# A change to a kernel

A Trainium2 kernel in raw Bass. Each change is traced through the code before it is run; then its result is given, and at the end why.

## The inputs

From the reference program:

~~~python
kernel_name = 'mk_adaln_ffn_d1_seqx_r4_8850f1'
_drawn_inputs = setup_inputs
def setup_inputs(seed: int=0):
    np.random.seed(seed)
    _w = jnp.asarray
    def _rec_inputs():
        import jax
        import jax.numpy as jnp
        _rk = jax.random.key(seed)
        x = -0.000125 + 0.9999 * jax.random.normal(jax.random.fold_in(_rk, 1), (64, 64, 256), jnp.float32)
        _lenS = 64 - jax.random.randint(jax.random.fold_in(_rk, 7), (64,), 0, max(1, 64 // 4) + 1, jnp.int32)
        _lenS2 = 64 - jax.random.randint(jax.random.fold_in(_rk, 8), (64,), 0, max(1, 64 // 4) + 1, jnp.int32)
        itok_B_0_30 = jax.random.randint(jax.random.fold_in(_rk, 11), (64,), 0, 31, jnp.int32)
        return (x, itok_B_0_30)
    x, itok_B_0_30 = _rec_inputs()
    def _L0_cond_setup():
        import jax, jax.numpy as jnp
        import numpy as np
        C, I, O = (32, 256, 256)
        B, T = (64, 128)
        key = jax.random.key(seed)
        kx, kc, kw, kb = jax.random.split(key, 4)
        x = jax.random.normal(kx, (B, T, I), dtype=jnp.float32)
        cat_ids = jax.random.randint(kc, (B,), 0, C)
        W = 0.02 * jax.random.normal(kw, (C, I, O), dtype=jnp.float32)
        b = jnp.zeros((C, O), dtype=jnp.float32)
        return {'x': x, 'cat_ids': cat_ids, 'W': W, 'b': b}
    _L0_cond_all = _L0_cond_setup()
    _L0_cond_in = {k: v for k, v in _L0_cond_all.items() if k in ('W', 'b')}
    del _L0_cond_all
    def _L0_ffn_setup():
        import jax, jax.numpy as jnp
        import numpy as np
        key = jax.random.key(seed)
        k1, k2, k3 = jax.random.split(key, 3)
        B, T, D, E = (4, 512, 256, 8)
        x = jax.random.normal(k1, (B, T, D), dtype=jnp.float32)
        gate_w = jax.random.normal(k2, (E, D), dtype=jnp.float32) * (1.0 / np.sqrt(D))
        bound = float(np.sqrt(6.0 / (D + D)))
        We = jax.random.uniform(k3, (E, D, D), dtype=jnp.float32, minval=-bound, maxval=bound)
        return {'x': x, 'gate_w': gate_w, 'We': We}
    _L0_ffn_all = _L0_ffn_setup()
    _L0_ffn_in = {k: v for k, v in _L0_ffn_all.items() if k in ('gate_w', 'We')}
    del _L0_ffn_all
    return {'x': x, 'itok_B_0_30': itok_B_0_30, 'L0_cond_W': _L0_cond_in['W'], 'L0_cond_b': _L0_cond_in['b'], 'L0_ffn_gate_w': _L0_ffn_in['gate_w'], 'L0_ffn_We': _L0_ffn_in['We']}
def setup_inputs(seed=0):
    import zlib
    import numpy as np
    out = dict(_drawn_inputs(seed))
    spreads = {'L0_cond_b': (0.0, 0.1)}
    factors = {}
    for name, (base, spread) in spreads.items():
        noise = np.random.default_rng([zlib.crc32(name.encode()), seed]).standard_normal(out[name].shape)
        drawn = base * np.exp(spread * noise) if base else spread * noise
        out[name] = jnp.asarray(drawn.astype(out[name].dtype))
    for name, factor in factors.items():
        out[name] = (out[name] * factor).astype(out[name].dtype)
    return out
~~~

## The kernel

This version passes the check below.

~~~python
from contextlib import ExitStack
import concourse.bass as bass
from concourse import mybir
F32 = mybir.dt.float32
F32R = mybir.dt.float32r
I32 = mybir.dt.int32
U32 = mybir.dt.uint32
ALU = mybir.AluOpType
ACT = mybir.ActivationFunctionType
P = 128
RING = 4
def build(nc, x, cat, W, bias, gate, We, out):
    B, T, D = x.shape
    C = W.shape[0]
    E = We.shape[0]
    K = D // P
    BT = P // T
    TILES = B * T // P
    BANKS = E // 2
    M = 2 * D
    assert K * P == D and BT * T == P and TILES % RING == 0 and M == 512
    x_t = x.rearrange("b t d -> (b t) d").rearrange("(n p) d -> n p d", p=P)
    out_t = out.rearrange("b t d -> (b t) d").rearrange("(n p) d -> n p d", p=P)
    ctx = ExitStack()
    with ctx:
        def sb(name, shape, dt=F32):
            return ctx.enter_context(nc.sbuf_tensor(name, shape, dt))
        def pb(name, shape, dt=F32):
            return ctx.enter_context(nc.psum_tensor(name, shape, dt))
        def sem(name):
            return ctx.enter_context(nc.semaphore(name))
        ident = sb("ident", [P, P])
        iota_e = sb("iota_e", [P, E])
        iota_c = sb("iota_c", [C, 1])
        cats = sb("cats", [1, B], I32)
        cats_all = sb("cats_all", [C, B], I32)
        cats_f = sb("cats_f", [C, B])
        onehot_c = sb("onehot_c", [C, B])
        bias_sb = sb("bias_sb", [C, D])
        bias_t = sb("bias_t", [P, K, B])
        gate_sb = sb("gate_sb", [E, D])
        gate_f = sb("gate_f", [P, K, E])
        gate_hl = sb("gate_hl", [P, K, 2, E], F32R)
        we_f = sb("we_f", [P, K, E * D])
        we_hi = sb("we_hi", [P, K, E * D], F32R)
        we_lo = sb("we_lo", [P, K, E * D], F32R)
        x_sb = sb("x_sb", [P, RING, D])
        w_sb = sb("w_sb", [P, RING, BT, K, D])
        w_hi = sb("w_hi", [P, 2, BT, K, D], F32R)
        w_lo = sb("w_lo", [P, 2, BT, K, D], F32R)
        xt = sb("xt", [P, 2, K, BT, 2, T], F32R)
        h_low = sb("h_low", [P, 2, K, BT, T])
        h_bias = sb("h_bias", [P, 2, K, BT, T])
        h_f = sb("h_f", [P, 2, K, BT, T])
        h_hi = sb("h_hi", [P, 2, K, P], F32R)
        h_lo = sb("h_lo", [P, 2, K, P], F32R)
        lg2 = sb("lg2", [P, 2, 2, E])
        lg = sb("lg", [P, 2, E])
        top = sb("top", [P, 2, 8])
        topi = sb("topi", [P, 2, 8], U32)
        topf = sb("topf", [P, 2, 2])
        ex = sb("ex", [P, 2, 1])
        den = sb("den", [P, 2, 1])
        w1 = sb("w1", [P, 2, 1])
        w2 = sb("w2", [P, 2, 1])
        wt1 = sb("wt1", [P, 2, E])
        wt2 = sb("wt2", [P, 2, E])
        wt = sb("wt", [P, 2, E])
        acc = sb("acc", [P, 2, 2, D])
        ps_turn = pb("ps_turn", [P, K, P])
        ps_cond = pb("ps_cond", [P, K, BT, 2, T])
        ps_gate = pb("ps_gate", [P, 512])
        ps_exp = [pb(f"ps_exp{j}", [P, M]) for j in range(BANKS)]
        small_in = sem("small_in")
        x_in = [sem(f"x_in{j}") for j in range(RING)]
        w_in = [sem(f"w_in{j}") for j in range(RING)]
        we_in = [sem(f"we_in{j}") for j in range(BANKS)]
        filled = sem("filled")
        ident_ok = sem("ident_ok")
        catsf_ok = sem("catsf_ok")
        onehot_ok = sem("onehot_ok")
        pre_pe = sem("pre_pe")
        pre_copied = sem("pre_copied")
        gatehi_ok = sem("gatehi_ok")
        gatelo_ok = sem("gatelo_ok")
        wehi_ok = sem("wehi_ok")
        welo_ok = sem("welo_ok")
        turned = sem("turned")
        xhi_ok = sem("xhi_ok")
        xlo_ok = sem("xlo_ok")
        whi_ok = sem("whi_ok")
        wlo_ok = sem("wlo_ok")
        conded = sem("conded")
        hlow_ok = sem("hlow_ok")
        hbias_ok = sem("hbias_ok")
        hf_ok = sem("hf_ok")
        hhi_ok = sem("hhi_ok")
        hlo_ok = sem("hlo_ok")
        gated = sem("gated")
        lg2_ok = sem("lg2_ok")
        lg_ok = sem("lg_ok")
        top_ok = sem("top_ok")
        topi_ok = sem("topi_ok")
        topf_ok = sem("topf_ok")
        ex_ok = sem("ex_ok")
        den_ok = sem("den_ok")
        w1_ok = sem("w1_ok")
        w2_ok = sem("w2_ok")
        wt12_ok = sem("wt12_ok")
        wt_ok = sem("wt_ok")
        banked = sem("banked")
        added = sem("added")
        stored = [sem(f"stored{j}") for j in range(2)]
        block = ctx.enter_context(nc.Block())
        def tiles(eng, step):
            for j in range(RING):
                step(j, j)
            with eng.Fori(1, TILES // RING - 1) as i:
                for j in range(RING):
                    step(i * RING + j, j)
            for j in range(RING):
                step(TILES - RING + j, j)
        def is_past(u, n):
            return not isinstance(u, int) or u >= n
        def is_within(u, n):
            return not isinstance(u, int) or u + n < TILES
        @block.sync
        def _(sp):
            sp.dma_start(cats[:], cat.rearrange("(a b) -> a b", a=1)).then_inc(small_in, 16)
            sp.dma_start(x_sb[:, 0, :], x_t[0]).then_inc(x_in[0], 16)
            sp.dma_start(x_sb[:, 1, :], x_t[1]).then_inc(x_in[1], 16)
            def load_w(u, j):
                for b in range(BT):
                    c = sp.value_load(cats[0:1, bass.ds(u * BT + b, 1)], min_val=0, max_val=C - 1)
                    sp.dma_start(w_sb[:, j, b], W[bass.ds(c, 1)].rearrange("a (k p) o -> p (a k) o", p=P)
                                 ).then_inc(w_in[j], 16)
            sp.wait_ge(small_in, 16 * 4)
            load_w(0, 0)
            load_w(1, 1)
            for n in range(BANKS):
                for e in (2 * n, 2 * n + 1):
                    sp.dma_start(we_f[:, :, e * D:(e + 1) * D], We[e].rearrange("(k p) m -> p k m", p=P)
                                 ).then_inc(we_in[n], 16)
                if n < 2:
                    sp.dma_start(x_sb[:, 2 + n, :], x_t[2 + n]).then_inc(x_in[2 + n], 16)
                    load_w(2 + n, 2 + n)
            def step(u, j):
                if is_within(u, RING):
                    sp.wait_ge(whi_ok, u + 1)
                    sp.wait_ge(wlo_ok, u + 1)
                    load_w(u + RING, j)
                sp.wait_ge(added, (u + 1) * E)
                sp.dma_start(out_t[bass.ds(u, 1)].rearrange("a p d -> p (a d)"), acc[:, j % 2, 1, :]
                             ).then_inc(stored[j % 2], 16)
                if is_within(u, RING):
                    sp.dma_start(x_sb[:, j, :], x_t[bass.ds(u + RING, 1)].rearrange("a p d -> p (a d)")
                                 ).then_inc(x_in[j], 16)
            tiles(sp, step)
            for j in range(2):
                sp.wait_ge(stored[j], 16 * TILES // 2)
        @block.gpsimd
        def _(pool):
            nc.gpsimd.memset(ident[:], 0.0).then_inc(filled, 1)
            nc.gpsimd.iota(iota_e[:], pattern=[[1, E]], base=0, channel_multiplier=0,
                           allow_small_or_imprecise_dtypes=True).then_inc(filled, 1)
            nc.gpsimd.iota(iota_c[:], pattern=[[0, 1]], base=0, channel_multiplier=1,
                           allow_small_or_imprecise_dtypes=True).then_inc(filled, 1)
            pool.wait_ge(filled, 3)
            nc.gpsimd.affine_select(out=ident[:], in_=ident[:], compare_op=ALU.not_equal, fill=1.0, base=0,
                                    pattern=[[-1, P]], channel_multiplier=1).then_inc(ident_ok, 1)
            def split_w(u, j):
                pool.wait_ge(whi_ok, u + 1)
                if is_past(u, 2):
                    pool.wait_ge(conded, u - 1)
                nc.gpsimd.tensor_tensor(w_lo[:, j % 2], w_sb[:, j], w_hi[:, j % 2].bitcast(F32),
                                        ALU.subtract).then_inc(wlo_ok, 1)
            def add_bias(u, j):
                pool.wait_ge(hlow_ok, u + 1)
                if not is_past(u, 1):
                    pool.wait_ge(pre_copied, 2)
                nc.gpsimd.tensor_tensor(h_bias[:, j % 2], h_low[:, j % 2],
                                        bias_t[:, :, bass.ds(u * BT, BT)].unsqueeze(3).to_broadcast([P, K, BT, T]),
                                        ALU.add).then_inc(hbias_ok, 1)
            def split_h(u, j):
                pool.wait_ge(hhi_ok, u + 1)
                if is_past(u, 2):
                    pool.wait_ge(banked, (u - 1) * BANKS)
                nc.gpsimd.tensor_tensor(h_lo[:, j % 2], h_f[:, j % 2].rearrange("p k b t -> p k (b t)"),
                                        h_hi[:, j % 2].bitcast(F32), ALU.subtract).then_inc(hlo_ok, 1)
            split_w(0, 0)
            split_w(1, 1)
            add_bias(0, 0)
            split_h(0, 0)
            def step(u, j):
                if is_within(u, 1):
                    add_bias(u + 1, (j + 1) % RING)
                    split_h(u + 1, (j + 1) % RING)
                if is_within(u, 2):
                    split_w(u + 2, (j + 2) % RING)
            tiles(pool, step)
        @block.scalar
        def _(act):
            act.dma_start(cats_all[:], cat.partition_broadcast(C)).then_inc(small_in, 16)
            act.dma_start(bias_sb[:], bias).then_inc(small_in, 16)
            act.dma_start(gate_sb[:], gate).then_inc(small_in, 16)
            def turn_hi(u, j):
                act.wait_ge(turned, u + 1)
                if is_past(u, 2):
                    act.wait_ge(conded, u - 1)
                nc.scalar.activation(xt[:, j % 2, :, :, 0, :], ps_turn[:].rearrange("p k (b t) -> p k b t", b=BT),
                                     ACT.Copy).then_inc(xhi_ok, 1)
            def w_high(u, j):
                act.wait_ge(w_in[j], (u // RING + 1) * 16 * BT if isinstance(u, int) else (u - j) * (16 * BT // RING) + 16 * BT)
                if is_past(u, 2):
                    act.wait_ge(conded, u - 1)
                    act.wait_ge(wlo_ok, u - 1)
                nc.scalar.activation(w_hi[:, j % 2], w_sb[:, j], ACT.Copy).then_inc(whi_ok, 1)
            def cond_low(u, j):
                act.wait_ge(conded, u + 1)
                if is_past(u, 2):
                    act.wait_ge(hbias_ok, u - 1)
                nc.scalar.activation(h_low[:, j % 2], ps_cond[:, :, :, 1, :], ACT.Copy).then_inc(hlow_ok, 1)
            def h_high(u, j):
                act.wait_ge(hf_ok, u + 1)
                if is_past(u, 2):
                    act.wait_ge(banked, (u - 1) * BANKS)
                    act.wait_ge(hlo_ok, u - 1)
                nc.scalar.activation(h_hi[:, j % 2], h_f[:, j % 2].rearrange("p k b t -> p k (b t)"),
                                     ACT.Copy).then_inc(hhi_ok, 1)
            act.wait_ge(pre_pe, 1)
            nc.scalar.activation(gate_f[:], ps_gate[:, 0:K * E].rearrange("p (k e) -> p k e", k=K),
                                 ACT.Copy).then_inc(pre_copied, 1)
            act.wait_ge(pre_copied, 1)
            nc.scalar.activation(gate_hl[:, :, 0, :], gate_f[:], ACT.Copy).then_inc(gatehi_ok, 1)
            turn_hi(0, 0)
            w_high(0, 0)
            act.wait_ge(pre_pe, 2)
            nc.scalar.activation(bias_t[:], ps_exp[0][:, 0:K * B].rearrange("p (k b) -> p k b", k=K),
                                 ACT.Copy).then_inc(pre_copied, 1)
            turn_hi(1, 1)
            w_high(1, 1)
            cond_low(0, 0)
            h_high(0, 0)
            for n in range(BANKS):
                act.wait_ge(we_in[n], 32)
                nc.scalar.activation(we_hi[:, :, n * M:(n + 1) * M], we_f[:, :, n * M:(n + 1) * M],
                                     ACT.Copy).then_inc(wehi_ok, 1)
            def step(u, j):
                act.wait_ge(gated, u + 1)
                if is_past(u, 2):
                    act.wait_ge(lg_ok, u - 1)
                nc.scalar.activation(lg2[:, j % 2], ps_gate[:, 0:2 * E].rearrange("p (s e) -> p s e", s=2),
                                     ACT.Copy).then_inc(lg2_ok, 1)
                if is_within(u, 1):
                    cond_low(u + 1, (j + 1) % RING)
                act.wait_ge(top_ok, u + 1)
                if is_past(u, 2):
                    act.wait_ge(w2_ok, u - 1)
                nc.scalar.activation(ex[:, j % 2], top[:, j % 2, 0:1], ACT.Exp, bias=top[:, j % 2, 1:2],
                                     scale=-1.0).then_inc(ex_ok, 1)
                if is_within(u, 2):
                    turn_hi(u + 2, (j + 2) % RING)
                if is_within(u, 1):
                    h_high(u + 1, (j + 1) % RING)
                if is_within(u, 2):
                    w_high(u + 2, (j + 2) % RING)
            tiles(act, step)
        @block.vector
        def _(dve):
            dve.wait_ge(small_in, 16 * 4)
            nc.vector.tensor_copy(cats_f[:], cats_all[:]).then_inc(catsf_ok, 1)
            dve.wait_ge(catsf_ok, 1)
            dve.wait_ge(filled, 3)
            nc.vector.tensor_scalar(onehot_c[:], cats_f[:], iota_c[:, 0:1], None, ALU.is_equal).then_inc(onehot_ok, 1)
            dve.wait_ge(gatehi_ok, 1)
            nc.vector.tensor_tensor(gate_hl[:, :, 1, :], gate_f[:], gate_hl[:, :, 0, :].bitcast(F32),
                                    ALU.subtract).then_inc(gatelo_ok, 1)
            def turn_lo(u, j):
                dve.wait_ge(xhi_ok, u + 1)
                nc.vector.tensor_tensor(xt[:, j % 2, :, :, 1, :], ps_turn[:].rearrange("p k (b t) -> p k b t", b=BT),
                                        xt[:, j % 2, :, :, 0, :].bitcast(F32), ALU.subtract).then_inc(xlo_ok, 1)
            def cond_sum(u, j):
                dve.wait_ge(hbias_ok, u + 1)
                if is_past(u, 2):
                    dve.wait_ge(hlo_ok, u - 1)
                nc.vector.tensor_tensor(h_f[:, j % 2], ps_cond[:, :, :, 0, :], h_bias[:, j % 2],
                                        ALU.add).then_inc(hf_ok, 1)
            turn_lo(0, 0)
            turn_lo(1, 1)
            cond_sum(0, 0)
            for n in range(BANKS):
                dve.wait_ge(wehi_ok, n + 1)
                nc.vector.tensor_tensor(we_lo[:, :, n * M:(n + 1) * M], we_f[:, :, n * M:(n + 1) * M],
                                        we_hi[:, :, n * M:(n + 1) * M].bitcast(F32), ALU.subtract).then_inc(welo_ok, 1)
            def step(u, j):
                s = j % 2
                if is_past(u, 2):
                    dve.wait_ge(ex_ok, u - 1)
                dve.wait_ge(lg2_ok, u + 1)
                nc.vector.tensor_tensor(lg[:, s], lg2[:, s, 0], lg2[:, s, 1], ALU.add).then_inc(lg_ok, 1)
                dve.wait_ge(filled, 3)
                dve.wait_ge(lg_ok, u + 1)
                nc.vector.max(top[:, s], lg[:, s]).then_inc(top_ok, 1)
                dve.wait_ge(filled, 3)
                dve.wait_ge(top_ok, u + 1)
                nc.vector.max_index(topi[:, s], top[:, s], lg[:, s]).then_inc(topi_ok, 1)
                dve.wait_ge(topi_ok, u + 1)
                nc.vector.tensor_copy(topf[:, s], topi[:, s, 0:2]).then_inc(topf_ok, 1)
                dve.wait_ge(ex_ok, u + 1)
                nc.vector.tensor_scalar_add(den[:, s], ex[:, s], 1.0).then_inc(den_ok, 1)
                dve.wait_ge(den_ok, u + 1)
                nc.vector.reciprocal(w1[:, s], den[:, s]).then_inc(w1_ok, 1)
                dve.wait_ge(w1_ok, u + 1)
                nc.vector.tensor_tensor(w2[:, s], ex[:, s], w1[:, s], ALU.mult).then_inc(w2_ok, 1)
                dve.wait_ge(w2_ok, u + 1)
                dve.wait_ge(topf_ok, u + 1)
                for wtn, wn, n in ((wt1, w1, 0), (wt2, w2, 1)):
                    nc.vector.tensor_scalar(wtn[:, s], iota_e[:], topf[:, s, n:n + 1], wn[:, s],
                                            ALU.is_equal, ALU.mult).then_inc(wt12_ok, 1)
                dve.wait_ge(wt12_ok, 2 * (u + 1))
                nc.vector.tensor_tensor(wt[:, s], wt1[:, s], wt2[:, s], ALU.add).then_inc(wt_ok, 1)
                dve.wait_ge(wt_ok, u + 1)
                if is_within(u, 1):
                    cond_sum(u + 1, (j + 1) % RING)
                if is_within(u, 2):
                    turn_lo(u + 2, (j + 2) % RING)
                if is_past(u, 2):
                    dve.wait_ge(stored[s], (u - j) * 8 + (j // 2) * 16)
                for e in range(E):
                    if e % 2 == 0:
                        dve.wait_ge(banked, u * BANKS + e // 2 + 1)
                    if e:
                        dve.wait_ge(added, u * E + e)
                    before = x_sb[:, j, :] if e == 0 else acc[:, s, (e + 1) % 2 , :]
                    nc.vector.scalar_tensor_tensor(
                        out=acc[:, s, e % 2, :], in0=ps_exp[e // 2][:, (e % 2) * D:(e % 2 + 1) * D],
                        scalar=wt[:, s, e:e + 1], in1=before, op0=ALU.mult, op1=ALU.add).then_inc(added, 1)
            tiles(dve, step)
        @block.tensor
        def _(pe):
            pe.wait_ge(small_in, 16 * 4)
            pe.wait_ge(ident_ok, 1)
            for k in range(K):
                last = nc.tensor.transpose(ps_gate[:, k * E:(k + 1) * E], gate_sb[:, k * P:(k + 1) * P],
                                           ident[0:E, 0:E])
            last.then_inc(pre_pe, 1)
            pe.wait_ge(onehot_ok, 1)
            for k in range(K):
                last = nc.tensor.matmul(ps_exp[0][:, k * B:(k + 1) * B], bias_sb[:, k * P:(k + 1) * P], onehot_c[:],
                                        start=True, stop=True)
            last.then_inc(pre_pe, 1)
            def turn(u, j):
                pe.wait_ge(x_in[j], (u // RING + 1) * 16 if isinstance(u, int) else (u - j) * (16 // RING) + 16)
                if is_past(u, 1):
                    pe.wait_ge(xlo_ok, u)
                for k in range(K):
                    last = nc.tensor.transpose(ps_turn[:, k, :], x_sb[:, j, k * P:(k + 1) * P], ident[:])
                last.then_inc(turned, 1)
            def cond(u, j):
                s = j % 2
                pe.wait_ge(xlo_ok, u + 1)
                pe.wait_ge(wlo_ok, u + 1)
                if is_past(u, 1):
                    pe.wait_ge(hf_ok, u)
                for b in range(BT):
                    for o in range(K):
                        n = 0
                        for k in range(K):
                            for w in (w_hi, w_lo):
                                n += 1
                                last = nc.tensor.matmul(ps_cond[:, o, b].rearrange("p s t -> p (s t)"),
                                                        w[:, s, b, k, o * P:(o + 1) * P],
                                                        xt[:, s, k, b].rearrange("p s t -> p (s t)"),
                                                        start=(n == 1), stop=(n == 2 * K))
                last.then_inc(conded, 1)
            turn(0, 0)
            turn(1, 1)
            cond(0, 0)
            def step(u, j):
                s = j % 2
                pe.wait_ge(hlo_ok, u + 1)
                if is_past(u, 1):
                    pe.wait_ge(lg2_ok, u)
                else:
                    pe.wait_ge(gatelo_ok, 1)
                    pe.wait_ge(pre_copied, 2)
                n = 0
                for k in range(K):
                    for h in (h_hi, h_lo):
                        n += 1
                        last = nc.tensor.matmul(ps_gate[:, 0:2 * E], h[:, s, k, :],
                                                gate_hl[:, k].rearrange("p s e -> p (s e)"),
                                                start=(n == 1), stop=(n == 2 * K))
                last.then_inc(gated, 1)
                if is_within(u, 1):
                    cond(u + 1, (j + 1) % RING)
                if is_within(u, 2):
                    turn(u + 2, (j + 2) % RING)
                for bank in range(BANKS):
                    if is_past(u, 1):
                        pe.wait_ge(added, (u - 1) * E + 2 * bank + 2)
                    else:
                        pe.wait_ge(welo_ok, bank + 1)
                    cols = slice(bank * M, (bank + 1) * M)
                    n = 0
                    for k in range(K):
                        for h, w in ((h_hi, we_hi), (h_hi, we_lo), (h_lo, we_hi)):
                            n += 1
                            last = nc.tensor.matmul(ps_exp[bank][:], h[:, s, k, :], w[:, k, cols],
                                                    start=(n == 1), stop=(n == 3 * K))
                    last.then_inc(banked, 1)
            tiles(pe, step)
def kernel(x, itok_B_0_30, L0_cond_W, L0_cond_b, L0_ffn_gate_w, L0_ffn_We):
    import numpy as np
    import concourse.bacc as bacc
    from concourse.bass_utils import run_bass_kernel_spmd as run
    nc = bacc.Bacc("TRN2", target_bir_lowering=False, num_devices=1)
    arrays, args = {}, []
    for name, a in (("x", x), ("cat", itok_B_0_30), ("W", L0_cond_W), ("bias", L0_cond_b),
                    ("gate", L0_ffn_gate_w), ("We", L0_ffn_We)):
        a = np.ascontiguousarray(a)
        arrays[name + "_dram"] = a
        args.append(nc.dram_tensor(name + "_dram", a.shape, mybir.dt.from_np(a.dtype), kind="ExternalInput").ap())
    out = nc.dram_tensor("out_dram", x.shape, F32, kind="ExternalOutput").ap()
    build(nc, *args, out)
    r = run(nc, [arrays], core_ids=[0])
    return r.results[0]["out_dram"]
~~~

## The check

Each version is built for the chip and then run in the instruction-level simulator with its race detector on. The run must end, and the outputs must be finite and agree with the reference within bounds. A version can fail by a data race, a semaphore race, a deadlock, NaN or inf, wrong values, a read of memory that it has not written, or a refusal by the build. The simulator fills memory that was never written with NaN and refuses most reads of bytes that still belong to an earlier tile.

## Change 1, to the kernel above

~~~diff
--- before.py
+++ after.py
@@ -46,27 +46,27 @@
         we_lo = sb("we_lo", [P, K, E * D], F32R)
         x_sb = sb("x_sb", [P, RING, D])
         w_sb = sb("w_sb", [P, RING, BT, K, D])
-        w_hi = sb("w_hi", [P, 2, BT, K, D], F32R)
-        w_lo = sb("w_lo", [P, 2, BT, K, D], F32R)
-        xt = sb("xt", [P, 2, K, BT, 2, T], F32R)
-        h_low = sb("h_low", [P, 2, K, BT, T])
-        h_bias = sb("h_bias", [P, 2, K, BT, T])
-        h_f = sb("h_f", [P, 2, K, BT, T])
-        h_hi = sb("h_hi", [P, 2, K, P], F32R)
-        h_lo = sb("h_lo", [P, 2, K, P], F32R)
-        lg2 = sb("lg2", [P, 2, 2, E])
-        lg = sb("lg", [P, 2, E])
-        top = sb("top", [P, 2, 8])
-        topi = sb("topi", [P, 2, 8], U32)
-        topf = sb("topf", [P, 2, 2])
-        ex = sb("ex", [P, 2, 1])
-        den = sb("den", [P, 2, 1])
-        w1 = sb("w1", [P, 2, 1])
-        w2 = sb("w2", [P, 2, 1])
-        wt1 = sb("wt1", [P, 2, E])
-        wt2 = sb("wt2", [P, 2, E])
-        wt = sb("wt", [P, 2, E])
-        acc = sb("acc", [P, 2, 2, D])
+        w_hi = sb("w_hi", [P, RING, BT, K, D], F32R)
+        w_lo = sb("w_lo", [P, RING, BT, K, D], F32R)
+        xt = sb("xt", [P, RING, K, BT, 2, T], F32R)
+        h_low = sb("h_low", [P, RING, K, BT, T])
+        h_bias = sb("h_bias", [P, RING, K, BT, T])
+        h_f = sb("h_f", [P, RING, K, BT, T])
+        h_hi = sb("h_hi", [P, RING, K, P], F32R)
+        h_lo = sb("h_lo", [P, RING, K, P], F32R)
+        lg2 = sb("lg2", [P, RING, 2, E])
+        lg = sb("lg", [P, RING, E])
+        top = sb("top", [P, RING, 8])
+        topi = sb("topi", [P, RING, 8], U32)
+        topf = sb("topf", [P, RING, 2])
+        ex = sb("ex", [P, RING, 1])
+        den = sb("den", [P, RING, 1])
+        w1 = sb("w1", [P, RING, 1])
+        w2 = sb("w2", [P, RING, 1])
+        wt1 = sb("wt1", [P, RING, E])
+        wt2 = sb("wt2", [P, RING, E])
+        wt = sb("wt", [P, RING, E])
+        acc = sb("acc", [P, RING, 2, D])
         ps_turn = pb("ps_turn", [P, K, P])
         ps_cond = pb("ps_cond", [P, K, BT, 2, T])
         ps_gate = pb("ps_gate", [P, 512])
@@ -110,7 +110,7 @@
         wt_ok = sem("wt_ok")
         banked = sem("banked")
         added = sem("added")
-        stored = [sem(f"stored{j}") for j in range(2)]
+        stored = [sem(f"stored{j}") for j in range(RING)]
         block = ctx.enter_context(nc.Block())
         def tiles(eng, step):
             for j in range(RING):
@@ -150,14 +150,14 @@
                     sp.wait_ge(wlo_ok, u + 1)
                     load_w(u + RING, j)
                 sp.wait_ge(added, (u + 1) * E)
-                sp.dma_start(out_t[bass.ds(u, 1)].rearrange("a p d -> p (a d)"), acc[:, j % 2, 1, :]
-                             ).then_inc(stored[j % 2], 16)
+                sp.dma_start(out_t[bass.ds(u, 1)].rearrange("a p d -> p (a d)"), acc[:, j, 1, :]
+                             ).then_inc(stored[j], 16)
                 if is_within(u, RING):
                     sp.dma_start(x_sb[:, j, :], x_t[bass.ds(u + RING, 1)].rearrange("a p d -> p (a d)")
                                  ).then_inc(x_in[j], 16)
             tiles(sp, step)
-            for j in range(2):
-                sp.wait_ge(stored[j], 16 * TILES // 2)
+            for j in range(RING):
+                sp.wait_ge(stored[j], 16 * TILES // RING)
         @block.gpsimd
         def _(pool):
             nc.gpsimd.memset(ident[:], 0.0).then_inc(filled, 1)
@@ -170,33 +170,34 @@
                                     pattern=[[-1, P]], channel_multiplier=1).then_inc(ident_ok, 1)
             def split_w(u, j):
                 pool.wait_ge(whi_ok, u + 1)
-                if is_past(u, 2):
-                    pool.wait_ge(conded, u - 1)
-                nc.gpsimd.tensor_tensor(w_lo[:, j % 2], w_sb[:, j], w_hi[:, j % 2].bitcast(F32),
+                if is_past(u, RING):
+                    pool.wait_ge(conded, u - RING + 1)
+                nc.gpsimd.tensor_tensor(w_lo[:, j], w_sb[:, j], w_hi[:, j].bitcast(F32),
                                         ALU.subtract).then_inc(wlo_ok, 1)
             def add_bias(u, j):
                 pool.wait_ge(hlow_ok, u + 1)
                 if not is_past(u, 1):
                     pool.wait_ge(pre_copied, 2)
-                nc.gpsimd.tensor_tensor(h_bias[:, j % 2], h_low[:, j % 2],
+                nc.gpsimd.tensor_tensor(h_bias[:, j], h_low[:, j],
                                         bias_t[:, :, bass.ds(u * BT, BT)].unsqueeze(3).to_broadcast([P, K, BT, T]),
                                         ALU.add).then_inc(hbias_ok, 1)
             def split_h(u, j):
                 pool.wait_ge(hhi_ok, u + 1)
-                if is_past(u, 2):
-                    pool.wait_ge(banked, (u - 1) * BANKS)
-                nc.gpsimd.tensor_tensor(h_lo[:, j % 2], h_f[:, j % 2].rearrange("p k b t -> p k (b t)"),
-                                        h_hi[:, j % 2].bitcast(F32), ALU.subtract).then_inc(hlo_ok, 1)
-            split_w(0, 0)
-            split_w(1, 1)
-            add_bias(0, 0)
-            split_h(0, 0)
+                if is_past(u, RING):
+                    pool.wait_ge(banked, (u - RING + 1) * BANKS)
+                nc.gpsimd.tensor_tensor(h_lo[:, j], h_f[:, j].rearrange("p k b t -> p k (b t)"),
+                                        h_hi[:, j].bitcast(F32), ALU.subtract).then_inc(hlo_ok, 1)
+            for n in range(3):
+                split_w(n, n)
+            for n in range(2):
+                add_bias(n, n)
+                split_h(n, n)
             def step(u, j):
-                if is_within(u, 1):
-                    add_bias(u + 1, (j + 1) % RING)
-                    split_h(u + 1, (j + 1) % RING)
                 if is_within(u, 2):
-                    split_w(u + 2, (j + 2) % RING)
+                    add_bias(u + 2, (j + 2) % RING)
+                    split_h(u + 2, (j + 2) % RING)
+                if is_within(u, 3):
+                    split_w(u + 3, (j + 3) % RING)
             tiles(pool, step)
         @block.scalar
         def _(act):
@@ -205,65 +206,81 @@
             act.dma_start(gate_sb[:], gate).then_inc(small_in, 16)
             def turn_hi(u, j):
                 act.wait_ge(turned, u + 1)
-                if is_past(u, 2):
-                    act.wait_ge(conded, u - 1)
-                nc.scalar.activation(xt[:, j % 2, :, :, 0, :], ps_turn[:].rearrange("p k (b t) -> p k b t", b=BT),
+                if is_past(u, RING):
+                    act.wait_ge(conded, u - RING + 1)
+                nc.scalar.activation(xt[:, j, :, :, 0, :], ps_turn[:].rearrange("p k (b t) -> p k b t", b=BT),
                                      ACT.Copy).then_inc(xhi_ok, 1)
             def w_high(u, j):
                 act.wait_ge(w_in[j], (u // RING + 1) * 16 * BT if isinstance(u, int) else (u - j) * (16 * BT // RING) + 16 * BT)
-                if is_past(u, 2):
-                    act.wait_ge(conded, u - 1)
-                    act.wait_ge(wlo_ok, u - 1)
-                nc.scalar.activation(w_hi[:, j % 2], w_sb[:, j], ACT.Copy).then_inc(whi_ok, 1)
+                if is_past(u, RING):
+                    act.wait_ge(conded, u - RING + 1)
+                    act.wait_ge(wlo_ok, u - RING + 1)
+                nc.scalar.activation(w_hi[:, j], w_sb[:, j], ACT.Copy).then_inc(whi_ok, 1)
             def cond_low(u, j):
                 act.wait_ge(conded, u + 1)
-                if is_past(u, 2):
-                    act.wait_ge(hbias_ok, u - 1)
-                nc.scalar.activation(h_low[:, j % 2], ps_cond[:, :, :, 1, :], ACT.Copy).then_inc(hlow_ok, 1)
+                if is_past(u, RING):
+                    act.wait_ge(hbias_ok, u - RING + 1)
+                nc.scalar.activation(h_low[:, j], ps_cond[:, :, :, 1, :], ACT.Copy).then_inc(hlow_ok, 1)
             def h_high(u, j):
                 act.wait_ge(hf_ok, u + 1)
-                if is_past(u, 2):
-                    act.wait_ge(banked, (u - 1) * BANKS)
-                    act.wait_ge(hlo_ok, u - 1)
-                nc.scalar.activation(h_hi[:, j % 2], h_f[:, j % 2].rearrange("p k b t -> p k (b t)"),
+                if is_past(u, RING):
+                    act.wait_ge(banked, (u - RING + 1) * BANKS)
+                    act.wait_ge(hlo_ok, u - RING + 1)
+                nc.scalar.activation(h_hi[:, j], h_f[:, j].rearrange("p k b t -> p k (b t)"),
                                      ACT.Copy).then_inc(hhi_ok, 1)
+            def gate_copy(u, j):
+                act.wait_ge(gated, u + 1)
+                if is_past(u, RING):
+                    act.wait_ge(lg_ok, u - RING + 1)
+                nc.scalar.activation(lg2[:, j], ps_gate[:, 0:2 * E].rearrange("p (s e) -> p s e", s=2),
+                                     ACT.Copy).then_inc(lg2_ok, 1)
+            def exp_second(u, j):
+                act.wait_ge(top_ok, u + 1)
+                if is_past(u, RING):
+                    act.wait_ge(w2_ok, u - RING + 1)
+                nc.scalar.activation(ex[:, j], top[:, j, 0:1], ACT.Exp, bias=top[:, j, 1:2],
+                                     scale=-1.0).then_inc(ex_ok, 1)
+            turn_hi(0, 0)
+            w_high(0, 0)
             act.wait_ge(pre_pe, 1)
             nc.scalar.activation(gate_f[:], ps_gate[:, 0:K * E].rearrange("p (k e) -> p k e", k=K),
                                  ACT.Copy).then_inc(pre_copied, 1)
             act.wait_ge(pre_copied, 1)
             nc.scalar.activation(gate_hl[:, :, 0, :], gate_f[:], ACT.Copy).then_inc(gatehi_ok, 1)
-            turn_hi(0, 0)
-            w_high(0, 0)
             act.wait_ge(pre_pe, 2)
             nc.scalar.activation(bias_t[:], ps_exp[0][:, 0:K * B].rearrange("p (k b) -> p k b", k=K),
                                  ACT.Copy).then_inc(pre_copied, 1)
             turn_hi(1, 1)
+            cond_low(0, 0)
             w_high(1, 1)
-            cond_low(0, 0)
             h_high(0, 0)
-            for n in range(BANKS):
+            turn_hi(2, 2)
+            cond_low(1, 1)
+            def we_high(n):
                 act.wait_ge(we_in[n], 32)
                 nc.scalar.activation(we_hi[:, :, n * M:(n + 1) * M], we_f[:, :, n * M:(n + 1) * M],
                                      ACT.Copy).then_inc(wehi_ok, 1)
+            we_high(0)
+            gate_copy(0, 0)
+            we_high(1)
+            exp_second(0, 0)
+            h_high(1, 1)
+            w_high(2, 2)
+            we_high(2)
+            we_high(3)
             def step(u, j):
-                act.wait_ge(gated, u + 1)
-                if is_past(u, 2):
-                    act.wait_ge(lg_ok, u - 1)
-                nc.scalar.activation(lg2[:, j % 2], ps_gate[:, 0:2 * E].rearrange("p (s e) -> p s e", s=2),
-                                     ACT.Copy).then_inc(lg2_ok, 1)
                 if is_within(u, 1):
-                    cond_low(u + 1, (j + 1) % RING)
-                act.wait_ge(top_ok, u + 1)
-                if is_past(u, 2):
-                    act.wait_ge(w2_ok, u - 1)
-                nc.scalar.activation(ex[:, j % 2], top[:, j % 2, 0:1], ACT.Exp, bias=top[:, j % 2, 1:2],
-                                     scale=-1.0).then_inc(ex_ok, 1)
+                    gate_copy(u + 1, (j + 1) % RING)
                 if is_within(u, 2):
-                    turn_hi(u + 2, (j + 2) % RING)
+                    cond_low(u + 2, (j + 2) % RING)
+                if is_within(u, 3):
+                    turn_hi(u + 3, (j + 3) % RING)
                 if is_within(u, 1):
-                    h_high(u + 1, (j + 1) % RING)
+                    exp_second(u + 1, (j + 1) % RING)
                 if is_within(u, 2):
-                    w_high(u + 2, (j + 2) % RING)
+                    h_high(u + 2, (j + 2) % RING)
+                if is_within(u, 3):
+                    w_high(u + 3, (j + 3) % RING)
             tiles(act, step)
         @block.vector
         def _(dve):
@@ -272,83 +289,110 @@
             dve.wait_ge(catsf_ok, 1)
             dve.wait_ge(filled, 3)
             nc.vector.tensor_scalar(onehot_c[:], cats_f[:], iota_c[:, 0:1], None, ALU.is_equal).then_inc(onehot_ok, 1)
+            def turn_lo(u, j):
+                dve.wait_ge(xhi_ok, u + 1)
+                nc.vector.tensor_tensor(xt[:, j, :, :, 1, :], ps_turn[:].rearrange("p k (b t) -> p k b t", b=BT),
+                                        xt[:, j, :, :, 0, :].bitcast(F32), ALU.subtract).then_inc(xlo_ok, 1)
+            def cond_sum(u, j):
+                dve.wait_ge(hbias_ok, u + 1)
+                if is_past(u, RING):
+                    dve.wait_ge(hlo_ok, u - RING + 1)
+                nc.vector.tensor_tensor(h_f[:, j], ps_cond[:, :, :, 0, :], h_bias[:, j],
+                                        ALU.add).then_inc(hf_ok, 1)
+            def logits(u, j):
+                if is_past(u, RING):
+                    dve.wait_ge(ex_ok, u - RING + 1)
+                dve.wait_ge(lg2_ok, u + 1)
+                nc.vector.tensor_tensor(lg[:, j], lg2[:, j, 0], lg2[:, j, 1], ALU.add).then_inc(lg_ok, 1)
+            def top_values(u, j):
+                dve.wait_ge(filled, 3)
+                dve.wait_ge(lg_ok, u + 1)
+                nc.vector.max(top[:, j], lg[:, j]).then_inc(top_ok, 1)
+            def top_experts(u, j):
+                dve.wait_ge(filled, 3)
+                dve.wait_ge(top_ok, u + 1)
+                nc.vector.max_index(topi[:, j], top[:, j], lg[:, j]).then_inc(topi_ok, 1)
+            def top_as_float(u, j):
+                dve.wait_ge(topi_ok, u + 1)
+                nc.vector.tensor_copy(topf[:, j], topi[:, j, 0:2]).then_inc(topf_ok, 1)
+            def denominator(u, j):
+                dve.wait_ge(ex_ok, u + 1)
+                nc.vector.tensor_scalar_add(den[:, j], ex[:, j], 1.0).then_inc(den_ok, 1)
+            def first_weight(u, j):
+                dve.wait_ge(den_ok, u + 1)
+                nc.vector.reciprocal(w1[:, j], den[:, j]).then_inc(w1_ok, 1)
+            def second_weight(u, j):
+                dve.wait_ge(w1_ok, u + 1)
+                nc.vector.tensor_tensor(w2[:, j], ex[:, j], w1[:, j], ALU.mult).then_inc(w2_ok, 1)
+            def spread_weights(u, j):
+                dve.wait_ge(w2_ok, u + 1)
+                dve.wait_ge(topf_ok, u + 1)
+                for wtn, wn, n in ((wt1, w1, 0), (wt2, w2, 1)):
+                    nc.vector.tensor_scalar(wtn[:, j], iota_e[:], topf[:, j, n:n + 1], wn[:, j],
+                                            ALU.is_equal, ALU.mult).then_inc(wt12_ok, 1)
+            def all_weights(u, j):
+                dve.wait_ge(wt12_ok, 2 * (u + 1))
+                nc.vector.tensor_tensor(wt[:, j], wt1[:, j], wt2[:, j], ALU.add).then_inc(wt_ok, 1)
+            def add_expert(u, j, e):
+                if e == 0:
+                    dve.wait_ge(wt_ok, u + 1)
+                    if is_past(u, RING):
+                        dve.wait_ge(stored[j], (u - j) * (16 // RING))
+                if e % 2 == 0:
+                    dve.wait_ge(banked, u * BANKS + e // 2 + 1)
+                if e:
+                    dve.wait_ge(added, u * E + e)
+                before = acc[:, j, (e + 1) % 2, :] if e else x_sb[:, j, :]
+                nc.vector.scalar_tensor_tensor(
+                    out=acc[:, j, e % 2, :], in0=ps_exp[e // 2][:, (e % 2) * D:(e % 2 + 1) * D],
+                    scalar=wt[:, j, e:e + 1], in1=before, op0=ALU.mult, op1=ALU.add).then_inc(added, 1)
+            def we_low(n):
+                dve.wait_ge(wehi_ok, n + 1)
+                nc.vector.tensor_tensor(we_lo[:, :, n * M:(n + 1) * M], we_f[:, :, n * M:(n + 1) * M],
+                                        we_hi[:, :, n * M:(n + 1) * M].bitcast(F32), ALU.subtract).then_inc(welo_ok, 1)
+            turn_lo(0, 0)
             dve.wait_ge(gatehi_ok, 1)
             nc.vector.tensor_tensor(gate_hl[:, :, 1, :], gate_f[:], gate_hl[:, :, 0, :].bitcast(F32),
                                     ALU.subtract).then_inc(gatelo_ok, 1)
-            def turn_lo(u, j):
-                dve.wait_ge(xhi_ok, u + 1)
-                nc.vector.tensor_tensor(xt[:, j % 2, :, :, 1, :], ps_turn[:].rearrange("p k (b t) -> p k b t", b=BT),
-                                        xt[:, j % 2, :, :, 0, :].bitcast(F32), ALU.subtract).then_inc(xlo_ok, 1)
-            def cond_sum(u, j):
-                dve.wait_ge(hbias_ok, u + 1)
-                if is_past(u, 2):
-                    dve.wait_ge(hlo_ok, u - 1)
-                nc.vector.tensor_tensor(h_f[:, j % 2], ps_cond[:, :, :, 0, :], h_bias[:, j % 2],
-                                        ALU.add).then_inc(hf_ok, 1)
-            turn_lo(0, 0)
             turn_lo(1, 1)
             cond_sum(0, 0)
-            for n in range(BANKS):
-                dve.wait_ge(wehi_ok, n + 1)
-                nc.vector.tensor_tensor(we_lo[:, :, n * M:(n + 1) * M], we_f[:, :, n * M:(n + 1) * M],
-                                        we_hi[:, :, n * M:(n + 1) * M].bitcast(F32), ALU.subtract).then_inc(welo_ok, 1)
+            turn_lo(2, 2)
+            cond_sum(1, 1)
+            we_low(0)
+            for part in (logits, top_values, top_experts, top_as_float):
+                part(0, 0)
+            we_low(1)
+            for part in (denominator, first_weight, second_weight, spread_weights, all_weights):
+                part(0, 0)
+            we_low(2)
+            we_low(3)
             def step(u, j):
-                s = j % 2
-                if is_past(u, 2):
-                    dve.wait_ge(ex_ok, u - 1)
-                dve.wait_ge(lg2_ok, u + 1)
-                nc.vector.tensor_tensor(lg[:, s], lg2[:, s, 0], lg2[:, s, 1], ALU.add).then_inc(lg_ok, 1)
-                dve.wait_ge(filled, 3)
-                dve.wait_ge(lg_ok, u + 1)
-                nc.vector.max(top[:, s], lg[:, s]).then_inc(top_ok, 1)
-                dve.wait_ge(filled, 3)
-                dve.wait_ge(top_ok, u + 1)
-                nc.vector.max_index(topi[:, s], top[:, s], lg[:, s]).then_inc(topi_ok, 1)
-                dve.wait_ge(topi_ok, u + 1)
-                nc.vector.tensor_copy(topf[:, s], topi[:, s, 0:2]).then_inc(topf_ok, 1)
-                dve.wait_ge(ex_ok, u + 1)
-                nc.vector.tensor_scalar_add(den[:, s], ex[:, s], 1.0).then_inc(den_ok, 1)
-                dve.wait_ge(den_ok, u + 1)
-                nc.vector.reciprocal(w1[:, s], den[:, s]).then_inc(w1_ok, 1)
-                dve.wait_ge(w1_ok, u + 1)
-                nc.vector.tensor_tensor(w2[:, s], ex[:, s], w1[:, s], ALU.mult).then_inc(w2_ok, 1)
-                dve.wait_ge(w2_ok, u + 1)
-                dve.wait_ge(topf_ok, u + 1)
-                for wtn, wn, n in ((wt1, w1, 0), (wt2, w2, 1)):
-                    nc.vector.tensor_scalar(wtn[:, s], iota_e[:], topf[:, s, n:n + 1], wn[:, s],
-                                            ALU.is_equal, ALU.mult).then_inc(wt12_ok, 1)
-                dve.wait_ge(wt12_ok, 2 * (u + 1))
-                nc.vector.tensor_tensor(wt[:, s], wt1[:, s], wt2[:, s], ALU.add).then_inc(wt_ok, 1)
-                dve.wait_ge(wt_ok, u + 1)
-                if is_within(u, 1):
-                    cond_sum(u + 1, (j + 1) % RING)
+                def ahead(part):
+                    if is_within(u, 1):
+                        part(u + 1, (j + 1) % RING)
+                ahead(logits)
+                ahead(top_values)
+                ahead(top_experts)
+                ahead(top_as_float)
+                if is_within(u, 3):
+                    turn_lo(u + 3, (j + 3) % RING)
+                add_expert(u, j, 0)
+                ahead(denominator)
+                add_expert(u, j, 1)
+                ahead(first_weight)
                 if is_within(u, 2):
-                    turn_lo(u + 2, (j + 2) % RING)
-                if is_past(u, 2):
-                    dve.wait_ge(stored[s], (u - j) * 8 + (j // 2) * 16)
-                for e in range(E):
-                    if e % 2 == 0:
-                        dve.wait_ge(banked, u * BANKS + e // 2 + 1)
-                    if e:
-                        dve.wait_ge(added, u * E + e)
-                    before = x_sb[:, j, :] if e == 0 else acc[:, s, (e + 1) % 2 , :]
-                    nc.vector.scalar_tensor_tensor(
-                        out=acc[:, s, e % 2, :], in0=ps_exp[e // 2][:, (e % 2) * D:(e % 2 + 1) * D],
-                        scalar=wt[:, s, e:e + 1], in1=before, op0=ALU.mult, op1=ALU.add).then_inc(added, 1)
+                    cond_sum(u + 2, (j + 2) % RING)
+                add_expert(u, j, 2)
+                ahead(second_weight)
+                add_expert(u, j, 3)
+                ahead(spread_weights)
+                add_expert(u, j, 4)
+                ahead(all_weights)
+                for e in range(5, E):
+                    add_expert(u, j, e)
             tiles(dve, step)
         @block.tensor
         def _(pe):
-            pe.wait_ge(small_in, 16 * 4)
-            pe.wait_ge(ident_ok, 1)
-            for k in range(K):
-                last = nc.tensor.transpose(ps_gate[:, k * E:(k + 1) * E], gate_sb[:, k * P:(k + 1) * P],
-                                           ident[0:E, 0:E])
-            last.then_inc(pre_pe, 1)
-            pe.wait_ge(onehot_ok, 1)
-            for k in range(K):
-                last = nc.tensor.matmul(ps_exp[0][:, k * B:(k + 1) * B], bias_sb[:, k * P:(k + 1) * P], onehot_c[:],
-                                        start=True, stop=True)
-            last.then_inc(pre_pe, 1)
             def turn(u, j):
                 pe.wait_ge(x_in[j], (u // RING + 1) * 16 if isinstance(u, int) else (u - j) * (16 // RING) + 16)
                 if is_past(u, 1):
@@ -357,7 +401,7 @@
                     last = nc.tensor.transpose(ps_turn[:, k, :], x_sb[:, j, k * P:(k + 1) * P], ident[:])
                 last.then_inc(turned, 1)
             def cond(u, j):
-                s = j % 2
+                s = j
                 pe.wait_ge(xlo_ok, u + 1)
                 pe.wait_ge(wlo_ok, u + 1)
                 if is_past(u, 1):
@@ -373,42 +417,59 @@
                                                         xt[:, s, k, b].rearrange("p s t -> p (s t)"),
                                                         start=(n == 1), stop=(n == 2 * K))
                 last.then_inc(conded, 1)
-            turn(0, 0)
-            turn(1, 1)
-            cond(0, 0)
-            def step(u, j):
-                s = j % 2
+            def logits(u, j):
                 pe.wait_ge(hlo_ok, u + 1)
                 if is_past(u, 1):
                     pe.wait_ge(lg2_ok, u)
                 else:
                     pe.wait_ge(gatelo_ok, 1)
-                    pe.wait_ge(pre_copied, 2)
                 n = 0
                 for k in range(K):
                     for h in (h_hi, h_lo):
                         n += 1
-                        last = nc.tensor.matmul(ps_gate[:, 0:2 * E], h[:, s, k, :],
+                        last = nc.tensor.matmul(ps_gate[:, 0:2 * E], h[:, j, k, :],
                                                 gate_hl[:, k].rearrange("p s e -> p (s e)"),
                                                 start=(n == 1), stop=(n == 2 * K))
                 last.then_inc(gated, 1)
+            def experts(u, j, bank):
+                if is_past(u, 1):
+                    pe.wait_ge(added, (u - 1) * E + 2 * bank + 2)
+                else:
+                    pe.wait_ge(welo_ok, bank + 1)
+                cols = slice(bank * M, (bank + 1) * M)
+                n = 0
+                for k in range(K):
+                    for h, w in ((h_hi, we_hi), (h_hi, we_lo), (h_lo, we_hi)):
+                        n += 1
+                        last = nc.tensor.matmul(ps_exp[bank][:], h[:, j, k, :], w[:, k, cols],
+                                                start=(n == 1), stop=(n == 3 * K))
+                last.then_inc(banked, 1)
+            pe.wait_ge(ident_ok, 1)
+            turn(0, 0)
+            pe.wait_ge(small_in, 16 * 4)
+            for k in range(K):
+                last = nc.tensor.transpose(ps_gate[:, k * E:(k + 1) * E], gate_sb[:, k * P:(k + 1) * P],
+                                           ident[0:E, 0:E])
+            last.then_inc(pre_pe, 1)
+            pe.wait_ge(onehot_ok, 1)
+            for k in range(K):
+                last = nc.tensor.matmul(ps_exp[0][:, k * B:(k + 1) * B], bias_sb[:, k * P:(k + 1) * P], onehot_c[:],
+                                        start=True, stop=True)
+            last.then_inc(pre_pe, 1)
+            turn(1, 1)
+            cond(0, 0)
+            turn(2, 2)
+            cond(1, 1)
+            logits(0, 0)
+            def step(u, j):
                 if is_within(u, 1):
-                    cond(u + 1, (j + 1) % RING)
+                    logits(u + 1, (j + 1) % RING)
                 if is_within(u, 2):
-                    turn(u + 2, (j + 2) % RING)
+                    cond(u + 2, (j + 2) % RING)
+                if is_within(u, 3):
+                    turn(u + 3, (j + 3) % RING)
                 for bank in range(BANKS):
-                    if is_past(u, 1):
-                        pe.wait_ge(added, (u - 1) * E + 2 * bank + 2)
-                    else:
-                        pe.wait_ge(welo_ok, bank + 1)
-                    cols = slice(bank * M, (bank + 1) * M)
-                    n = 0
-                    for k in range(K):
-                        for h, w in ((h_hi, we_hi), (h_hi, we_lo), (h_lo, we_hi)):
-                            n += 1
-                            last = nc.tensor.matmul(ps_exp[bank][:], h[:, s, k, :], w[:, k, cols],
-                                                    start=(n == 1), stop=(n == 3 * K))
-                    last.then_inc(banked, 1)
+                    experts(u, j, bank)
             tiles(pe, step)
 def kernel(x, itok_B_0_30, L0_cond_W, L0_cond_b, L0_ffn_gate_w, L0_ffn_We):
     import numpy as np
~~~

### Trace

1. The diff in order.
 - Slot buffers from `w_hi` to `acc` grow from 2 to `RING` = 4 slots; `stored` grows from 2 to 4 semaphores.
 - sync: stores read `acc[:, j, 1, :]` and count on `stored[j]`; the final waits use `16 * TILES // RING`.
 - gpsimd: slots become `j`, back-waits use `RING`; the prologue becomes three `split_w`, then two pairs of `add_bias` and `split_h`; the step runs at u+2 and u+3.
 - scalar: the same slots and distances, new `gate_copy`, `exp_second`, `we_high`, and a new prologue order.
 - vector: the step is cut into parts, run one tile ahead and interleaved with `add_expert`; `turn_lo` runs three ahead and `cond_sum` two ahead.
 - tensor: `turn(0, 0)` moves before the gate transposes; `logits` and `experts` become functions; `pre_copied` is no longer waited on; lookahead is 1, 2, 3.

2. Shapes: B = T = 64, D = 256, so K = 2, BT = 2, TILES = 32, E = 8, BANKS = 4. Space per partition: `we_f`, `we_hi`, `we_lo`, `w_sb`, `w_hi`, `w_lo` take 16 KiB each, 96 KiB together. `xt` and `acc` take 8 KiB each, and `x_sb` plus the five h buffers 4 KiB each, 24 KiB. With about 5 KiB of small tensors the sum is near 141 KiB, far below the roughly 208 KiB the Trainium skill's SBUF page gives as usable. PSUM declarations do not change.

3. Does dropping `pe.wait_ge(pre_copied, 2)` let the PE overwrite `ps_gate` or `ps_exp[0]` too early? `logits(0, 0)` waits `gatelo_ok` 1, which follows `gatehi_ok`, whose copy comes after `act.wait_ge(pre_copied, 1)`; the read of `ps_gate` is therefore complete. For `ps_exp[0]`, `logits(0, 0)` waits `hlo_ok` 1, reached through `hhi_ok`, `hf_ok`, `hbias_ok`, and `add_bias(0, 0)` waits `pre_copied` 2. Both reads are ordered by that chain.

4. Does a single-buffered PSUM tensor suffer from deeper lookahead? `turn(u)` waits `xlo_ok` >= u, so `ps_turn` is drained by the vector engine first. `cond(u)` waits `hf_ok` >= u, and `cond_sum` follows `hbias_ok`, which follows `cond_low`; both readers of `ps_cond` are done. `logits(u)` waits `lg2_ok` >= u for `ps_gate`. `experts` waits `added` >= (u - 1) * 8 + 2 * bank + 2, the second add from that bank. Every producer keeps its drain wait.

5. Store counts: at u = 4, j = 0, `dve.wait_ge(stored[j], (u - j) * (16 // RING))` gives 16, one store. At u = 31, j = 3 it gives 28 * 4 = 112, seven stores (tiles 3 to 27). The final wait is 128, eight stores per slot. The final slot is 1, since `add_expert` with e = 7 writes `acc[:, j, 1, :]`. These counts agree.

6. Now the prologues, whose engine orders must fit together. Each engine takes its own stream in program order, and a wait stops everything behind it on that engine.
 GpSimd: `for n in range(3): split_w(n, n)`, then `add_bias(0, 0)`, `split_h(0, 0)`, `add_bias(1, 1)`, `split_h(1, 1)`.
 Scalar: `turn_hi(0)`, `w_high(0)`, the gate and bias copies, `turn_hi(1)`, `cond_low(0)`, `w_high(1)`, `h_high(0)`, `turn_hi(2)`, `cond_low(1)`, `we_high(0)`, `gate_copy(0)`, `we_high(1)`, `exp_second(0)`, `h_high(1)`, `w_high(2)`.

7. Can GpSimd get through its three splits? `split_w(0)` waits `whi_ok` 1, met by `w_high(0)`, which needs `w_in[0]` at 32 from two loads. `split_w(1)` waits `whi_ok` 2, met by `w_high(1)`; that one stands behind `cond_low(0)`, which needs `conded` 1. `cond(0, 0)` needs `xlo_ok` 1 and `wlo_ok` 1, both available without `add_bias`. So `whi_ok` reaches 2 and `wlo_ok` reaches 2.

8. `split_w(2)` executes `pool.wait_ge(whi_ok, u + 1)` with u = 2, a wait for 3. The only third increment comes from `w_high(2, 2)` on the scalar engine. Ahead of it stands `h_high(0, 0)`, with `act.wait_ge(hf_ok, u + 1)`, a wait for 1. `hf_ok` is incremented only by `cond_sum`, and `cond_sum(0, 0)` executes `dve.wait_ge(hbias_ok, u + 1)`, a wait for 1. `hbias_ok` is incremented only by `add_bias`, whose first call on GpSimd stands after `split_w(2)`.

9. Is there another way out of this ring? No other line increments `whi_ok`, `hf_ok` or `hbias_ok`, and no DMA touches them. The waits carry no condition on data: GpSimd waits for scalar, scalar for vector, vector for GpSimd. The stopped values are `whi_ok` = 2, `hf_ok` = 0, `hbias_ok` = 0. The old prologue placed only `split_w(0)` and `split_w(1)` before `add_bias(0, 0)`, and scalar ran both `w_high(0)` and `w_high(1)` before `h_high(0)`. The third split breaks that agreement.

10. What do the others do meanwhile? The PE finishes `cond(0, 0)` and `turn(2, 2)` only if `xlo_ok` is 2: `turn_lo(1, 1)` precedes `cond_sum(0, 0)` on vector, so it is. Then `cond(1, 1)` stops at `hf_ok` 1. Sync refills `w_sb` slot 0 after `whi_ok` 1 and `wlo_ok` 1, then waits `added` 8 for ever. No engine can go on.

11. Can a race be met before the stop? The refill by `load_w(4, 0)` follows both readers of slot 0, and its increments of `w_in[0]` come after the scalar wait for 32 was passed, since `whi_ok` is 1. `turn(1)` overwrites `ps_turn` after `xlo_ok` 1, `turn(2)` after 2. The reads of `gate_f` and `gate_hl` by vector follow `gatehi_ok`. Nothing unordered is run before the stop.

12. Would the steady state have agreed? GpSimd's step runs `add_bias(u+2)`, `split_h(u+2)`, `split_w(u+3)`, and scalar's runs `cond_low(u+2)`, `h_high(u+2)`, `w_high(u+3)`: the same order. The fault lies in the prologue alone.

13. Weighing: space, slots, store counts and PSUM drains hold. The ring through `whi_ok` 3, `hf_ok` 1 and `hbias_ok` 1 closes on every schedule, in the first tile. The forecast is a deadlock before any output is stored.

Verdict before the run: it deadlocks (chance of passing: 2 in 100).

### Result

The version deadlocked.

~~~text
DeadlockException: Deadlock detected!
simulate(): machine quiescent with 55 timeline(s) still parked — deadlock:
  core 0 I-1004: parked on SemWait { wait: SyncWait { sync_type: semaphore, id: 130, ant_name: Some("hbias_ok"), wait_mode: sem_ge_imm, wait_value: Some(1), wait_reg: None }, receive_overhead_ns: 7 }
  core 0 I-1763: parked on SemWait { wait: SyncWait { sync_type: semaphore, id: 131, ant_name: Some("hf_ok"), wait_mode: sem_ge_imm, wait_value: Some(1), wait_reg: None }, receive_overhead_ns: 29 }
[cut]
~~~

## Trying a fix

Step 8 found this ring: I-1004, parked on `hbias_ok` 1, is `cond_sum(0, 0)`; I-1763, on `hf_ok` 1, is likely `h_high(0, 0)`. The rest is cut. `split_w(2, 2)` must follow `split_h(1, 1)`, because scalar runs `h_high(1, 1)` before `w_high(2, 2)`.

~~~diff
--- before.py
+++ after.py
@@ -188,9 +188,10 @@
                 nc.gpsimd.tensor_tensor(h_lo[:, j], h_f[:, j].rearrange("p k b t -> p k (b t)"),
                                         h_hi[:, j].bitcast(F32), ALU.subtract).then_inc(hlo_ok, 1)
-            for n in range(3):
+            for n in range(2):
                 split_w(n, n)
             for n in range(2):
                 add_bias(n, n)
                 split_h(n, n)
+            split_w(2, 2)
             def step(u, j):
                 if is_within(u, 2):
~~~

Both bias additions and both h splits now precede the wait for `whi_ok` 3, matching the scalar order. `cond(2, 2)` needs `wlo_ok` 3 only in the first PE step, after `logits(1, 1)`, so the late split closes no new ring. Counts and space stay unchanged. The remaining risk is a race in the interleaved vector loop that the deadlock hid; the slot waits at distance `RING` make that unlikely. Chance of passing: 87 in 100.

The patched version passed the check.

The pass confirms that moving the third split cures the ring; the patched version was not run on a chip. "`split_w(2, 2)` must follow `split_h(1, 1)`" is too strong: the scalar order requires only `split_h(0, 0)` and `add_bias(1, 1)` first. Placing I-1763 at `h_high(0, 0)` was a guess; it may be `cond(1, 1)`, which waits for the same count. GpSimd's wait for `whi_ok` 3 is not among the printed lines; that side of the ring is read from the code. Lookahead and waits stay; the third split is queued later. Moving scalar's `w_high(2, 2)` ahead of `h_high(0, 0)` is another place, not run.

## Why change 1 failed

The rule comes from the code: a wait stops what follows it in its engine's stream. A chip would hang as well; the Trainium skill's page on debugging hangs names unsatisfiable semaphore waits as a cause (not run).

The trace in hindsight. The forecast before the first run was right. Step 8 decided it, with step 9 excluding other increments. The pass of the patched version, which changes only the GpSimd prologue, bears out in the simulator the steady order of step 12 and the doubts closed in steps 2 to 5: space, `pre_copied`, PSUM drains and store counts.

To carry over. When a change alters the order of calls in an engine's stream, as a deeper lookahead does in a prologue, list each engine's calls side by side and check that no engine waits for a call that stands, on another engine, behind work depending on its own later calls.
